# A change to a kernel

A Trainium2 kernel in raw Bass. Each change is traced through the code before it is run; then its result is given, and at the end why.

## The inputs

From the reference program:

~~~python
kernel_name = 'mk_adaln_d1_jaxref_r2_60d3a0'
~~~

The reference program's inputs, by name, type and shape:

~~~text
L0_attn_hidden_states: float32 [1, 8192, 512]
L0_attn_Wq: float32 [512, 512]
L0_attn_bq: float32 [512]
L0_attn_Wk: float32 [512, 512]
L0_attn_bk: float32 [512]
L0_attn_Wv: float32 [512, 512]
L0_attn_bv: float32 [512]
L0_attn_Wo: float32 [512, 512]
L0_attn_bo: float32 [512]
L0_ffn_Wv: float32 [512, 512]
L0_ffn_bv: float32 [512]
L0_ffn_Wg: float32 [8, 512]
L0_ffn_bg: float32 [8]
L0_ffn_Wp: float32 [8, 8, 512]
L0_ffn_alpha: float32 []
L0_ffn_g_r: float32 [8]
L0_ffn_b_r: float32 [8]
L0_ffn_g_c: float32 [8]
L0_ffn_b_c: float32 [8]
L0_ffn_W1: float32 [8, 32, 512]
L0_ffn_b1: float32 [8, 32]
L0_ffn_W2: float32 [8, 512, 32]
L0_ffn_b2: float32 [8, 512]
L0_c: float32 [1, 512]
L0_wmod: float32 [512, 3072]
~~~

## The kernel

This version passes the check below. Parts that the changes do not touch are left out, as marked.

~~~python
from contextlib import ExitStack
import concourse.bass as bass
from concourse import mybir
ALU = mybir.AluOpType
ACT = mybir.ActivationFunctionType
AX = mybir.AxisListType
F32 = mybir.dt.float32
F32R = mybir.dt.float32r
P = 128
D = 512
KB = D // P
HEADS = 16
# ... lines 13 to 32 left out
def f32(ap):
    return ap.bitcast(F32)
# ... lines 35 to 40 left out
def sweep_pairs(step, first, last):
    for j in range(first, last + 1):
        step(j)
def prep_job(i, n):
    return [j for j in PREP.get(i, [])[n:n + 1] if j]
def live(t, tiles):
    return not isinstance(t, int) or 0 <= t < tiles
# ... lines 48 to 55 left out
def build(nc, x, Wq, bq, Wk, bk, Wv, bv, Wo, bo, fWv, fbv, Wg, bg, Wp, alpha, g_r, b_r, g_c, b_c,
# ... lines 57 to 59 left out
    J = T // 2
# ... lines 61 to 68 left out
    with ctx:
        def sb(name, shape, dt=F32, stack=ctx):
            return stack.enter_context(nc.sbuf_tensor(name, shape, dt))
        def sem(name):
            return ctx.enter_context(nc.semaphore(name))
        ps = ctx.enter_context(nc.psum_tensor("ps", [P, 8, D], F32))
# ... lines 75 to 117 left out
        b2st = sb("b2st", [P, 2, D], F32R)
# ... lines 119 to 164 left out
        qTf = sb("qTf", [P, 2, D], F32, late)
        g_hi = sb("g_hi", [P, KB, D], F32R, late)
        g_lo = sb("g_lo", [P, KB, D], F32R, late)
        qT_hi = sb("qT_hi", [P, 2, D], F32R, late)
        qT_lo = sb("qT_lo", [P, 2, D], F32R, late)
# ... lines 170 to 200 left out
        wT_hi = sb("wT_hi", [P, P], F32R, late)
# ... lines 202 to 288 left out
        qz_done = sem("qz_done")
# ... lines 290 to 309 left out
        ex_done = sem("ex_done")
        marked_done = sem("marked_done")
        wn_done = sem("wn_done")
        wsum_done = sem("wsum_done")
        winv_done = sem("winv_done")
        wt_done = sem("wt_done")
        wth_done = sem("wth_done")
        aw_done = sem("aw_done")
        qT_done = sem("qT_done")
        qTh_done = sem("qTh_done")
        qTl_done = sem("qTl_done")
        o_psum = sem("o_psum")
        x1_done = sem("x1_done")
        x2_done = sem("x2_done")
        x2T_psum = sem("x2T_psum")
        x2T_turned = sem("x2T_turned")
        x2_out = [sem("x2_out0"), sem("x2_out1")]
        x2_back = [sem("x2_back0"), sem("x2_back1")]
        x2Th_done = sem("x2Th_done")
        x2Tl_done = sem("x2Tl_done")
        f_psum = sem("f_psum")
        zf_done = sem("zf_done")
        sq_done = sem("sq_done")
        th_done = sem("th_done")
        c2_done = sem("c2_done")
# ... lines 335 to 340 stand in the diff
        fin_done = sem("fin_done")
        stored = [sem("stored0"), sem("stored1")]
        def q_of(j):
            return q_in[:, j % 2 * 2 * D:(j % 2 + 1) * 2 * D]
        def x1_of(j, h):
            return x1[:, (j % 3 * 2 + h) * D:(j % 3 * 2 + h + 1) * D]
        bank_xT = ps[:, 4, :]
        bank_k, bank_q = ps[:, 6, :], ps[:, 7, :]
        bank_qaT, bank_x2T = ps[:, 4, :], ps[:, 5, :]
        def bank_y(h):
            return ps[:, h, :]
        def bank_v(j, h):
            return bank_o(h) if j == J - 1 else bank_y(h)
        FIRST_TURNED, LAST_TURNED = 3, J - 2
        two_aT = ps[:, 4:6, 0:2 * P]
        def by_pe(j):
            return j < FIRST_TURNED or j > LAST_TURNED
        def bank_o(h):
            return ps[:, 2 + 4 * h, :]
        def bank_f(h):
            return ps[:, 3 + 4 * h, 0:C]
        JOBS = ["sa", "bk"]
        BANK = {"sa": 0, "bk": 2}
        K_BANK, Q_BANK = (5, 6, 7, 2), (3, 5, 7, 4)
        for step_jobs in PREP.values():
# ... lines 366 to 379 left out
        def bank_free(eng, j):
# ... lines 381 to 383 left out
            elif before:
# ... lines 385 to 412 left out
        def _(sp):
# ... lines 414 to 512 left out
            sp.wait_ge(qz_done, 1)
# ... lines 514 to 516 left out
            sp.wait_ge(qz_done, 2)
            q_load(3)
            sp.wait_ge(qz_done, 3)
# ... lines 520 to 537 left out
            def step_b(j):
                if live(j + 3, J):
                    sp.wait_ge(qz_done, j + 2)
# ... lines 541 to 544 left out
                if live(j, J) and not by_pe(j):
# ... lines 546 to 553 left out
            sweep_pairs(step_b, 2, J + 1)
# ... lines 555 to 557 left out
        def _(pool):
# ... lines 559 to 573 left out
            nc.gpsimd.memset(raw_cat[:, CG - 1, :], 0.0).then_inc(rows_cleared, 1)
            link(nc.gpsimd.memset(ks_acc[:], 0.0))
            pool.wait_ge(dve_const, 1)
            def step(i, s):
                if live(i + 2, T):
                    wait_count(pool, veps_done, i + 3)
                    nc.gpsimd.tensor_tensor(rstd[:, s:s + 1], veps[:, s:s + 1], neg_half[:, 0:1],
                                            ALU.pow).then_inc(rstd_done, 1)
                if live(i + 1, T):
                    pool.wait_ge(xnh_done, i + 2)
                    pool.wait_ge(xn_done, i + 2)
                    nc.gpsimd.tensor_tensor(moved(xn_lo[:, 1 - s, :], i + 1), kept(xn[:, 1 - s, :], i + 1),
                                            moved(f32(xn_hi[:, 1 - s, :]), i + 1), ALU.subtract).then_inc(xnl_done, 1)
                if live(i, T):
                    pool.wait_ge(kf_done, i + 1)
                    wait_count(pool, ks_done, i)
                    nc.gpsimd.tensor_tensor(ks_acc[:], ks_acc[:], kf[:, s, :], ALU.add).then_inc(ks_done, 1)
            def biased_x(j):
                pool.wait_ge(bx_in, 16 * (j + 1))
                wait_count(pool, x1_done, 2 * (j - 1))
                nc.gpsimd.tensor_tensor(xb[:, j % 2, :, :], xin[:], bo_ga[:].unsqueeze(1).to_broadcast([P, 2, D]),
                                        ALU.add).then_inc(xb_done, 1)
            def q_times_ks(j):
                pool.wait_ge(q_back, 64 * (j + 1))
                wait_count(pool, den_done, j)
                nc.gpsimd.tensor_tensor(qks[:].rearrange("p h (g f) -> p (h g) f", f=P),
# ... lines 600 to 609 stand in the diff
                nc.gpsimd.tensor_tensor(cn[:].rearrange("p h e -> p (h e)"), c2[:].rearrange("p h e -> p (h e)"),
                                        half[:], ALU.pow).then_inc(cn_done, 1)
            def row_scale(j):
                pool.wait_ge(bveps_done, j + 1)
                wait_count(pool, x2_done, 2 * j)
                nc.gpsimd.tensor_tensor(rstd[:], veps[:], neg_half[:, 0:2], ALU.pow).then_inc(brstd_done, 1)
                pool.wait_ge(brstd_done, j + 1)
                nc.gpsimd.tensor_tensor(shift[:], neg_mean[:], rstd[:], ALU.mult).then_inc(shift_done, 1)
            def router_scale(j):
                pool.wait_ge(rve_done, j + 1)
                wait_count(pool, s2_done, j)
                nc.gpsimd.tensor_tensor(rrs[:].rearrange("p h k -> p (h k)"), rve[:], neg_half[:, 0:4],
                                        ALU.pow).then_inc(rrs_done, 1)
            sweep_tiles(step, -2, T - 2)
            pool.wait_ge(weights_ready, 1)
            nc.gpsimd.memset(kvm[:], 0.0).then_inc(kv_cleared, 1)
            biased_x(0)
            step(T - 1, (T - 1) % 2)
            pool.wait_ge(ksq_done, KB)
            q_times_ks(0)
            nc.gpsimd.memset(sx[:], SENTINEL).then_inc(b_cleared, 1)
            nc.gpsimd.memset(top[:], SENTINEL).then_inc(b_cleared, 1)
# ... lines 632 to 638 stand in the diff
            row_scale(1)
            q_times_ks(3)
            probe_norms(0)
# ... lines 642 to 659 stand in the diff
                if live(j + 1, J):
                    biased_x(j + 1)
            sweep_pairs(step_b, 3, J)
        @block.scalar
        def _(act):
            act.wait_ge(c_in, 16)
            nc.scalar.activation(c_col[:, 1, :], c_col[:, 0, :], ACT.Exp, scale=-1.0).then_inc(c_exp, 1)
            def hi_scaled(j, dst, col):
                act.wait_ge(prep_psum, JOB[j] + 1)
                nc.scalar.activation(dst, bank(j)[:, 0:dst.shape[1]], ACT.Copy, scale=col).then_inc(prep_hi, 1)
            def hi_tmp(j, dst):
                act.wait_ge(prep_tmp, TMP[j] + 1)
                nc.scalar.copy(dst, wtmp[:, TMP[j] % 2, :]).then_inc(prep_hi, 1)
            def prepare(i, n):
                for j in prep_job(i, n):
                    b = int(j[-1]) if j[-1].isdigit() else 0
                    if j in ("ga", "gb"):
                        act.wait_ge(prep_psum, JOB[j] + 1)
                        nc.scalar.copy(wtmp[:, 1, :], bank(j)).then_inc(prep_taken, 1)
                    elif j[:2] == "fv":
                        hi_tmp(j, v_hi[:, b, :])
                    elif j[:2] == "w2":
                        hi_tmp(j, w2_hi[:, b, :])
                    elif j[0] == "u":
                        hi_scaled(j, c_hi[:, b, :], cb1_col[:, b:b + 1])
                    elif j == "bc":
                        act.wait_ge(w2_in, 16 * SMALL_LOADS)
                        nc.scalar.activation(al[:, 1:2], al[:, 0:1], ACT.Exp, scale=-1.0).then_inc(al_exp, 1)
            def xT_high(i, s):
# ... lines 689 to 691 left out
                nc.scalar.copy(xT_hi[:, 1 - s, :], bank_xT).then_inc(xTh_done, 1)
            def xn_high(i, s):
# ... lines 694 to 696 left out
                nc.scalar.copy(moved(xn_hi[:, s, :], i), kept(xn[:, s, :], i)).then_inc(xnh_done, 1)
            def evacuate(banks, turn, b, raw_turned, done):
                act.wait_ge(raw_turned, b + 1)
                nc.scalar.copy(turn[b], ps[:, banks[b], :]).then_inc(done, 1)
# ... lines 701 to 719 left out
            for n in range(2):
                nc.scalar.copy(wtmp[:, n, :], ps[:, n, :]).then_inc(rows_kept, 1)
            def step(i, s):
# ... lines 723 to 727 left out
                if live(i, T):
# ... lines 729 to 737 left out
                    wait_count(act, kl_done, i - 1)
                    nc.scalar.copy(k_hi[:, s, :], kf[:, s, :]).then_inc(kh_done, 1)
                if live(i + 1, T):
                    xn_high(i + 1, 1 - s)
                prepare(i, 1)
            sweep_tiles(step, 0, T - 1)
            def x2T_high(j, h):
                t = 2 * j + h
                if j < FIRST_TURNED:
                    act.wait_ge(x2T_psum, t + 1)
                elif by_pe(j):
                    act.wait_ge(x2T_psum, 2 * FIRST_TURNED + h + 1)
                else:
                    act.wait_ge(x2T_turned, 2 * (j - FIRST_TURNED) + h + 1)
                wait_count(act, y_v_done, t - 1)
                nc.scalar.copy(xT_hi[:, h, :], bank_x2T).then_inc(x2Th_done, 1)
            def qT_high(j, h):
                t = 2 * j + h
                act.wait_ge(qT_done, j + 1)
                wait_count(act, o_psum, t - 1)
                wait_count(act, qTl_done, t - 1)
                nc.scalar.copy(qT_hi[:, h, :], qTf[:, h, :]).then_inc(qTh_done, 1)
            def den_plus_eps(j):
                act.wait_ge(den_done, j + 1)
                wait_count(act, zr_done, j)
                nc.scalar.activation(den_eps[:], den[:], ACT.Copy, bias=1e-6).then_inc(deneps_done, 1)
# ... lines 764 to 771 stand in the diff
                nc.scalar.activation(sq[:], zf[:, :, HID:HID + PV], ACT.Square, scale=PD ** -0.5).then_inc(sq_done, 1)
                wait_count(act, hz_done, j)
                nc.scalar.activation(th[:], zf[:, :, 0:HID], ACT.Tanh, scale=0.5).then_inc(th_done, 1)
            def exponentials(j):
                act.wait_ge(sm_done, j + 1)
                wait_count(act, wn_done, j)
                nc.scalar.activation(ex[:], sm[:], ACT.Exp).then_inc(ex_done, 1)
            def deviations(j, h):
                t = 2 * j + h
                act.wait_ge(x1_done, t + 1)
                wait_count(act, shift_done, j)
                nc.scalar.activation(neg_mean[:, h:h + 1], row_sum[:, h:h + 1], ACT.Copy,
                                     scale=-1.0 / D).then_inc(neg_mean_done, 1)
                if j <= FIRST_TURNED:
                    wait_count(act, x2T_psum, t - 1)
                else:
                    act.wait_ge(x2_out[h], 16 * (j - FIRST_TURNED))
                act.wait_ge(neg_mean_done, t + 1)
                nc.scalar.activation(xn[:, h, :], x1_of(j, h), ACT.Square, bias=neg_mean[:, h:h + 1],
                                     accum_out=sq_sum[:, h:h + 1]).then_inc(sq_sum_done, 1)
            def variances_eps(j):
                act.wait_ge(sq_sum_done, 2 * j + 2)
                wait_count(act, brstd_done, j)
                nc.scalar.activation(veps[:], sq_sum[:], ACT.Copy, bias=EPS, scale=1.0 / D).then_inc(bveps_done, 1)
            def normalised(j, h):
                act.wait_ge(shift_done, j + 1)
                dst, src = (xn[:, h, :], x1_of(j, h)) if by_pe(j) else (quarters(xn[:, h, :]), natural(x1_of(j, h)))
                nc.scalar.activation(dst, src, ACT.Identity, bias=shift[:, h:h + 1],
                                     scale=rstd[:, h:h + 1]).then_inc(x2_done, 1)
# ... lines 801 to 806 left out
            den_plus_eps(0)
            qT_high(0, 0)
            qT_high(0, 1)
            for b in range(KB):
                act.wait_ge(prep_psum, JOB[f"g{b}"] + 1)
                nc.scalar.copy(g_hi[:, b, :], bank(f"g{b}")).then_inc(prep_hi, 1)
            den_plus_eps(1)
            qT_high(1, 0)
            deviations(0, 0)
            deviations(0, 1)
            variances_eps(0)
            qT_high(1, 1)
            normalised(0, 0)
            normalised(0, 1)
            x2T_high(0, 0)
            deviations(1, 0)
            x2T_high(0, 1)
            deviations(1, 1)
            variances_eps(1)
            q_exponential(T - 1, 1)
            normalised(1, 0)
            den_plus_eps(2)
            normalised(1, 1)
            functions(0)
            x2T_high(1, 0)
            qT_high(2, 0)
            qT_high(2, 1)
            x2T_high(1, 1)
            exponentials(0)
            den_plus_eps(3)
            deviations(2, 0)
            aT_high(0)
            deviations(2, 1)
            variances_eps(2)
            functions(1)
            normalised(2, 0)
            normalised(2, 1)
            x2T_high(2, 0)
# ... lines 845 to 877 stand in the diff
            steps = [0]
            def link(ins):
                steps[0] += 1
                ins.then_inc(dve_step, 1)
                dve.wait_ge(dve_step, steps[0])
            nc.vector.memset(neg_half[:], -0.5)
            nc.vector.memset(half[:], 0.5)
            nc.vector.memset(b2raw[:], 0.0).then_inc(b2_zeroed, 1)
            nc.vector.memset(ones[:], 1.0).then_inc(dve_const, 1)
            def statistics(i, s):
                dve.wait_ge(x_in[s], landed(i, s))
                nc.vector.bn_stats(stats[:, s, :], xin[:, s, :]).then_inc(stats_done, 1)
                dve.wait_ge(stats_done, i + 1)
            def mean_var(i, s):
                nc.vector.bn_aggr(mv[:, s, :], stats[:, s, :]).then_inc(mv_done, 1)
            def var_eps(i, s):
                dve.wait_ge(mv_done, i + 1)
                nc.vector.tensor_scalar(veps[:, s:s + 1], mv[:, s, 1:2], EPS, None, ALU.add).then_inc(veps_done, 1)
            def normed(i, s):
                dve.wait_ge(rstd_done, i + 1)
                if isinstance(i, int) and i <= 3:
                    wait_count(dve, xTb_done, i - 1)
                else:
                    dve.wait_ge(xn_out[s], bounced(i - 2, s))
                wait_count(dve, xnh_done, i - 1)
                wait_count(dve, xnl_done, i - 1)
                dst, src = (xn[:, s, :], xin[:, s, :]) if i < 2 else (quarters(xn[:, s, :]), natural(xin[:, s, :]))
                nc.vector.tensor_scalar(dst, src, mv[:, s, 0:1], rstd[:, s:s + 1],
                                        ALU.subtract, ALU.mult).then_inc(xn_done, 1)
# ... lines 907 to 911 left out
            def xT_low(i, s):
                dve.wait_ge(xTh_done, i + 1)
                wait_count(dve, q_psum, i - 1)
                nc.vector.tensor_tensor(xT_lo[:, s, :], bank_xT, f32(xT_hi[:, s, :]), ALU.subtract).then_inc(xTl_done, 1)
# ... lines 916 to 938 left out
            def low(j, src, col, hi, lo):
                dve.wait_ge(prep_hi, HI[j] + 1)
                return nc.vector.scalar_tensor_tensor(out=lo, in0=src, scalar=col, in1=f32(hi),
                                                      op0=ALU.mult, op1=ALU.subtract)
# ... lines 943 to 989 left out
            def gate(j, v):
# ... lines 991 to 993 left out
                link(nc.vector.tensor_scalar(sign, sign, 1.0, None, ALU.subtract))
# ... lines 995 to 1011 left out
            def tmp_low(j, lo, hi):
                dve.wait_ge(prep_tmp, TMP[j] + 1)
                dve.wait_ge(prep_hi, HI[j] + 1)
                return nc.vector.tensor_tensor(lo, wtmp[:, TMP[j] % 2, :], f32(hi), ALU.subtract)
            LOGITS = slice(HID + PV, C)
            def prepare(i, n):
                for j in prep_job(i, n):
# ... lines 1019 to 1027 left out
                    if j[:3] == "cat":
# ... lines 1029 to 1034 left out
                        nc.vector.tensor_scalar(catT[:, b, LOGITS], catT[:, b, LOGITS], small[:, 1:2], None,
                                                ALU.subtract).then_inc(cat_done, 1)
# ... lines 1037 to 1057 left out
                    elif j == "bv":
                        taken_by(nc.vector.tensor_tensor(bvp_col[:], bank(j)[:, 0:KB], bv_col, ALU.add), j)
                    elif j == "sb":
                        nc.vector.tensor_copy(sb_col[:], bank(j)[:, 0:KB])
                        taken_by(nc.vector.tensor_scalar(cb1_col[:], bank(j)[:, KB:2 * KB], 1.0, None, ALU.add), j)
                    elif j[:2] == "fv":
                        tmp_low(j, v_lo[:, b, :], v_hi[:, b, :])
                        accumulate(acc_fv[:], bank(j), sb_col[:, b:b + 1], b == 0)
                    elif j[0] == "u":
                        low(j, bank(j)[:, 0:C], cb1_col[:, b:b + 1], c_hi[:, b, :], c_lo[:, b, :])
                        accumulate(acc_c[:], bank(j)[:, 0:C], sb_col[:, b:b + 1], False)
                    elif j == "bc":
# ... lines 1070 to 1073 left out
                        link(nc.vector.tensor_scalar(bcat[:, LOGITS], bcat[:, LOGITS], small[:, 1:2], None, ALU.subtract))
                        taken_by(nc.vector.tensor_tensor(bf_row[:], bank(j)[:, 0:C], bcat[:], ALU.add), j)
                    elif j == "bfv":
                        taken_by(nc.vector.tensor_tensor(b2raw[:], bank(j), b2raw[:], ALU.add), j)
                        link(nc.vector.tensor_tensor(b2raw[:], b2raw[:], gb, ALU.mult))
                        for h in range(2):
                            hi, lo = slice(64 * h, 64 * h + 2 * E), slice(64 * h + 32, 64 * h + 32 + E)
                            nc.vector.tensor_copy(b2st[hi, h, :], b2raw[hi, :])
                            link(nc.vector.tensor_copy(b2st[lo, h, :], b2raw[lo, :]))
                            link(nc.vector.tensor_tensor(b2st[lo, h, :], b2raw[lo, :], f32(b2st[lo, h, :]), ALU.subtract))
# ... lines 1084 to 1094 left out
            def b2_and_value_bias():
                dve.wait_ge(w2_in, 16 * SMALL_LOADS)
                dve.wait_ge(mod2_done, 4 * KB)
                nc.vector.memset(f32(b2st[:]), 0.0)
# ... lines 1099 to 1115 left out
            def step(i, s):
# ... lines 1117 to 1142 left out
                if live(i, T):
# ... lines 1144 to 1152 left out
                    nc.vector.tensor_tensor(k_lo[:, s, :], kf[:, s, :], f32(k_hi[:, s, :]), ALU.subtract).then_inc(kl_done, 1)
# ... lines 1154 to 1166 left out
            def denominators(j):
                dve.wait_ge(qks_done, j + 1)
                wait_count(dve, deneps_done, j)
                nc.vector.tensor_reduce(den[:].rearrange("p h n -> p (h n)"), qks[:].rearrange("p h (n d) -> p (h n) d", d=DH),
                                        AX.X, ALU.add).then_inc(den_done, 1)
            def inverses(j):
                dve.wait_ge(deneps_done, j + 1)
                wait_count(dve, qz_done, j)
                nc.vector.reciprocal(zr[:], den_eps[:]).then_inc(zr_done, 1)
            def scaled_q(j):
                dve.wait_ge(zr_done, j + 1)
                wait_count(dve, qT_done, j)
                nc.vector.tensor_tensor(
                    qz[:].rearrange("p h (n d) -> p (h n) d", d=DH),
                    q_of(j).rearrange("p (n d) -> p n d", d=DH),
                    zr[:].rearrange("p h n -> p (h n)").unsqueeze(2).to_broadcast([P, 2 * HEADS, DH]),
                    ALU.mult).then_inc(qz_done, 1)
            def residual(j, h):
                t = 2 * j + h
                dve.wait_ge(o_psum, t + 1)
                dve.wait_ge(xb_done, j + 1)
                wait_count(dve, neg_mean_done, t - 1)
                nc.vector.scalar_tensor_tensor(out=x1_of(j, h), in0=bank_o(h), scalar=1.0, in1=xb[:, j % 2, h, :],
                                               op0=ALU.mult, op1=ALU.add,
                                               accum_out=row_sum[:, h:h + 1]).then_inc(x1_done, 1)
            def x2T_low(j, h):
                t = 2 * j + h
                dve.wait_ge(x2Th_done, t + 1)
                nc.vector.tensor_tensor(xT_lo[:, h, :], bank_x2T, f32(xT_hi[:, h, :]), ALU.subtract).then_inc(x2Tl_done, 1)
            def turned_x2(j, h):
                dve.wait_ge(x2_back[h], 64 * (j - 2))
                dve.wait_ge(x2Tl_done, 2 * j + h)
                dve.wait_ge(aTl_done, j - 1)
                nc.vector.transpose(bank_x2T.rearrange("p (j g t) -> p g j t", j=KB, g=KB),
                                    x2q[:, h, :].rearrange("p (g j f) -> p g j f", g=KB, j=KB)).then_inc(x2T_turned, 1)
            def qT_low(j, h):
                t = 2 * j + h
                dve.wait_ge(qTh_done, t + 1)
                nc.vector.tensor_tensor(qT_lo[:, h, :], qTf[:, h, :], f32(qT_hi[:, h, :]), ALU.subtract).then_inc(qTl_done, 1)
            def turned_q(j):
                dve.wait_ge(qz_done, j + 1)
                wait_count(dve, qTl_done, 2 * j)
                nc.vector.transpose(qTf[:].rearrange("p h (j g t) -> p h g j t", j=KB, g=KB),
                                    qz[:].rearrange("p h (g j f) -> p h g j f", g=KB, j=KB)).then_inc(qT_done, 1)
            def aT_low(j):
                dve.wait_ge(aTh_done, j + 1)
                nc.vector.tensor_tensor(aT_lo[:], two_aT, f32(aT_hi[:]), ALU.subtract).then_inc(aTl_done, 1)
            def biased(j, h):
                t = 2 * j + h
                dve.wait_ge(f_psum, t + 1)
                wait_count(dve, th_done, j)
                nc.vector.tensor_tensor(zf[:, h, 0:C], bank_f(h), bf_row[:], ALU.add).then_inc(zf_done, 1)
            def probes(j):
                dve.wait_ge(sq_done, j + 1)
                wait_count(dve, cn_done, j)
                nc.vector.tensor_reduce(c2[:].rearrange("p h e -> p (h e)"), sq[:].rearrange("p h (e q) -> p (h e) q", q=PD),
                                        AX.X, ALU.add).then_inc(c2_done, 1)
            def finished(j, h):
                t = 2 * j + h
                dve.wait_ge(y_psum, t + 1)
                if isinstance(j, int) and j == 0:
                    dve.wait_ge(q_out[h], landed(T - 2 + h, h))
                wait_count(dve, stored[h], 16 * j)
                nc.vector.tensor_tensor(out_t[:, h, :], bank_v(j, h),
                                        x1_of(j, h), ALU.add).then_inc(fin_done, 1)
            def gated(j):
                dve.wait_ge(th_done, j + 1)
                nc.vector.scalar_tensor_tensor(out=hz[:], in0=th[:], scalar=1.0, in1=zf[:, :, 0:HID],
                                               op0=ALU.add, op1=ALU.mult).then_inc(hz_done, 1)
            def variances(j):
                dve.wait_ge(cn_done, j + 1)
                nc.vector.tensor_reduce(csum[:], cn[:], AX.X, ALU.add).then_inc(csum_done, 1)
                dve.wait_ge(csum_done, j + 1)
                nc.vector.scalar_tensor_tensor(out=zf[:, :, C:C + E], in0=over(csum[:], [P, 2, E]), scalar=-1.0 / E,
                                               in1=cn[:], op0=ALU.mult, op1=ALU.add).then_inc(cc_done, 1)
                dve.wait_ge(cc_done, j + 1)
                rc = zf[:, :, HID + PV:C + E]
                nc.vector.tensor_tensor(rsq[:].rearrange("p h k e -> p h (k e)"), rc, rc, ALU.mult).then_inc(rsq_done, 1)
                nc.vector.tensor_tensor(rcg[:].rearrange("p h k e -> p h (k e)"), rc,
                                        g_rows.unsqueeze(1).to_broadcast([P, 2, 2 * E]), ALU.mult).then_inc(rcg_done, 1)
                dve.wait_ge(rsq_done, j + 1)
                nc.vector.tensor_reduce(rvar[:], rsq[:].rearrange("p h k e -> p (h k) e"), AX.X, ALU.add).then_inc(rvar_done, 1)
                dve.wait_ge(rvar_done, j + 1)
                nc.vector.tensor_scalar(rve[:], rvar[:], 1.0 / E, EPS, ALU.mult, ALU.add).then_inc(rve_done, 1)
            def scores(j):
                dve.wait_ge(rrs_done, j + 1)
                dve.wait_ge(rcg_done, j + 1)
                nc.vector.tensor_tensor(s2[:], rcg[:], rrs[:].unsqueeze(3).to_broadcast([P, 2, 2, E]),
                                        ALU.mult).then_inc(s2_done, 1)
                dve.wait_ge(s2_done, j + 1)
                nc.vector.tensor_tensor(s3[:], s2[:, :, 0, :], s2[:, :, 1, :], ALU.add).then_inc(s3_done, 1)
                dve.wait_ge(s3_done, j + 1)
                nc.vector.tensor_tensor(sx[:, :, 0:E], s3[:], bias_row.unsqueeze(1).to_broadcast([P, 2, E]),
                                        ALU.add).then_inc(sx_done, 1)
                dve.wait_ge(sx_done, j + 1)
                for h in range(2):
                    nc.vector.max(m8[:, h, :], sx[:, h, 0:E]).then_inc(m8_done, 1)
                dve.wait_ge(m8_done, 2 * j + 2)
                nc.vector.tensor_copy(top[:, :, 0:2], m8[:, :, 0:2]).then_inc(top_done, 1)
                nc.vector.tensor_tensor(sm[:], sx[:, :, 0:E], over(m8[:, :, 0], [P, 2, E]), ALU.subtract).then_inc(sm_done, 1)
                dve.wait_ge(top_done, j + 1)
                for h in range(2):
                    nc.vector.match_replace(marked[:, h, 0:14], top[:, h, :], sx[:, h, 0:14], TAKEN).then_inc(marked_done, 1)
            def weights(j):
                dve.wait_ge(ex_done, j + 1)
                dve.wait_ge(marked_done, 2 * j + 2)
                nc.vector.scalar_tensor_tensor(out=wn[:], in0=marked[:, :, 0:E], scalar=TAKEN, in1=ex[:],
                                               op0=ALU.is_equal, op1=ALU.mult).then_inc(wn_done, 1)
                dve.wait_ge(wn_done, j + 1)
                nc.vector.tensor_reduce(wsum[:], wn[:], AX.X, ALU.add).then_inc(wsum_done, 1)
                dve.wait_ge(wsum_done, j + 1)
                nc.vector.reciprocal(winv[:], wsum[:]).then_inc(winv_done, 1)
                dve.wait_ge(winv_done, j + 1)
                nc.vector.tensor_tensor(wt[:], wn[:], over(winv[:], [P, 2, E]), ALU.mult).then_inc(wt_done, 1)
                dve.wait_ge(wt_done, j + 1)
                dve.wait_ge(hz_done, j + 1)
                wait_count(dve, aT_psum, j)
                ws_pair = ws[:].rearrange("p (h r e) -> p h r e", h=2, r=2)
                nc.vector.tensor_copy(ws_pair[:, :, :, 0:E].bitcast(F32R),
                                      wt[:].unsqueeze(2).to_broadcast([P, 2, 2, E])).then_inc(wth_done, 1)
                nc.vector.tensor_tensor(
                    aw[:].rearrange("p h (e i) -> p h e i", i=INNER),
                    hz[:].rearrange("p h (e i) -> p h e i", i=INNER),
                    wt[:].unsqueeze(3).to_broadcast([P, 2, E, INNER]), ALU.mult)
                dve.wait_ge(wth_done, j + 1)
                nc.vector.tensor_tensor(ws_pair[:, :, 0, E:2 * E], wt[:], ws_pair[:, :, 0, 0:E],
                                        ALU.subtract).then_inc(aw_done, 1)
# ... lines 1294 to 1306 left out
            denominators(0)
            inverses(0)
            full("kv")
            dve.wait_ge(kv_cleared, 1)
            for i in range(KB):
                last = nc.vector.tensor_tensor(kvm[quarter(i), :, quarter(i)],
# ... lines 1313 to 1315 left out
            scaled_q(0)
            turned_q(0)
            denominators(1)
            for b in range(KB):
                j = f"g{b}"
                dve.wait_ge(prep_hi, HI[j] + 1)
                nc.vector.tensor_tensor(g_lo[:, b, :], bank(j), f32(g_hi[:, b, :]), ALU.subtract).then_inc(prep_taken, 1)
            inverses(1)
            scaled_q(1)
            turned_q(1)
            residual(0, 0)
            residual(0, 1)
            qT_low(1, 0)
            q_biased(T - 1, 1)
            qT_low(1, 1)
            residual(1, 0)
            x2T_low(0, 0)
            residual(1, 1)
            x2T_low(0, 1)
            denominators(2)
            biased(0, 0)
            biased(0, 1)
            inverses(2)
            scaled_q(2)
            probes(0)
            gated(0)
            turned_q(2)
            x2T_low(1, 0)
            qT_low(2, 0)
            dve.wait_ge(b_cleared, 3)
            variances(0)
            x2T_low(1, 1)
            qT_low(2, 1)
            scores(0)
            weights(0)
            q_feature(T - 1, 1)
            residual(2, 0)
            denominators(3)
            inverses(3)
            residual(2, 1)
            biased(1, 0)
# ... lines 1357 to 1399 stand in the diff
                if live(j, J) and not by_pe(j):
                    turned_x2(j, 0)
                if live(j, J):
# ... lines 1403 to 1409 stand in the diff
        @block.tensor
        def _(pe):
            pe.wait_ge(dve_const, 1)
            pe.wait_ge(pool_const, 1)
            def three(dst, parts, start, stop, low_ready=None, n_low=0, taken=None, between=None):
                for n, (ah, al_, bh, bl) in enumerate(parts):
                    if taken is not None:
                        pe.wait_ge(prep_taken, TAKE[taken[n]] + 1)
                    nc.tensor.matmul(dst, ah, bh, start=start and n == 0, stop=False)
                    nc.tensor.matmul(dst, ah, bl, start=False, stop=False)
                if between is not None:
                    between()
                if low_ready is not None:
                    pe.wait_ge(low_ready, n_low)
                for n, (ah, al_, bh, bl) in enumerate(parts):
                    last = nc.tensor.matmul(dst, al_, bh, start=False, stop=stop and n == len(parts) - 1)
                return last
            def transposes(j, raw, fb):
                bank_free(pe, j)
                for n in range(KB):
                    last = nc.tensor.transpose(natural(bank(j))[:, :, n, :], raw[:, n, fb * P:(fb + 1) * P], ident[:])
                last.then_inc(prep_psum, 1)
            def sum_rows(j, acc):
                bank_free(pe, j)
                nc.tensor.matmul(bank(j)[:, 0:acc.shape[1]], ones[:], acc, start=True, stop=True).then_inc(prep_psum, 1)
# ... lines 1435 to 1482 left out
            def prepare(i, n):
                for j in prep_job(i, n):
# ... lines 1485 to 1490 left out
                    elif j in SUMS:
                        pe.wait_ge(mod2_done, KB * (SUMS[j] + 1))
                        sum_rows(j, mod2[:, SUMS[j], :])
                    elif j == "bv":
# ... lines 1495 to 1497 left out
                    elif j == "sb":
# ... lines 1499 to 1502 left out
                    elif j[:2] == "fv":
                        pe.wait_ge(fv_in, 16 * KB)
                        transposes(j, raw_fv, b)
                    elif j[0] == "u":
# ... lines 1507 to 1512 left out
                    elif j == "bc":
                        pe.wait_ge(acc_step, SUMMED["u3"] + 1)
                        sum_rows(j, acc_c[:])
                    elif j == "bfv":
# ... lines 1517 to 1571 left out
            pe.wait_ge(prep_taken, TAKE["kv"] + 1)
            for b in range(KB):
                nc.tensor.matmul(bank(f"g{b}"), kvm[:, b, :], woT[:, b, :], start=True, stop=True).then_inc(prep_psum, 1)
            def out_product(j, h, between=None):
                t = 2 * j + h
                pe.wait_ge(qTh_done, t + 1)
                wait_count(pe, x1_done, t - 1)
                three(bank_o(h), [(qT_hi[:, h, b * P:(b + 1) * P], qT_lo[:, h, b * P:(b + 1) * P],
                                g_hi[:, b, :], g_lo[:, b, :]) for b in range(KB)], True, True,
                      qTl_done, t + 1, ["g0", "g1", "g2", "g3"] if t == 0 else None, between).then_inc(o_psum, 1)
            def x2_blocks(h):
                return [(xT_hi[:, h, b * P:(b + 1) * P], xT_lo[:, h, b * P:(b + 1) * P]) for b in range(KB)]
            def fused_product(j, h):
                t = 2 * j + h
                pe.wait_ge(x2Th_done, t + 1)
                wait_count(pe, zf_done, t - 1)
                three(bank_f(h), [(*a, c_hi[:, b, :], c_lo[:, b, :]) for b, a in enumerate(x2_blocks(h))],
                      True, True, x2Tl_done, t + 1).then_inc(f_psum, 1)
            def value_product(j, h):
                t = 2 * j + h
                if j == J - 1:
                    pe.wait_ge(x1_done, t + 1)
                else:
                    wait_count(pe, fin_done, t - 1)
                three(bank_v(j, h), [(*a, v_hi[:, b, :], v_lo[:, b, :]) for b, a in enumerate(x2_blocks(h))],
                      True, False).then_inc(y_v_done, 1)
# ... lines 1598 to 1607 stand in the diff
                    last = nc.tensor.transpose(dst[:, blk], src[:, blk], ident[:])
                return last
            def turn_hidden(j):
                pe.wait_ge(aw_done, j + 1)
                wait_count(pe, aTl_done, j)
                pe.wait_ge(x2Tl_done, min(2 * j + 4, T))
                nc.tensor.transpose(bank_qaT[:, 2 * P:3 * P], ws[:], ident[:])
                turn(bank_qaT, aw[:, 0, :], 2)
                turn(bank_x2T, aw[:, 1, :], 2).then_inc(aT_psum, 1)
            def turn_x2(j, h):
                t = 2 * j + h
                pe.wait_ge(x2_done, t + 1)
                wait_count(pe, x2Tl_done, t)
                wait_count(pe, aTl_done, j - 1)
                turn(bank_x2T, xn[:, h, :], KB).then_inc(x2T_psum, 1)
            out_product(0, 0)
            out_product(0, 1)
            out_product(1, 0)
            out_product(1, 1, lambda: turn_x2(0, 0))
            turn_x2(0, 1)
            pe.wait_ge(zq_done, T)
            fused_product(0, 0)
            fused_product(0, 1)
            value_product(0, 0)
            turn_x2(1, 0)
            value_product(0, 1)
            turn_x2(1, 1)
            def step_b(j):
# ... lines 1636 to 1644 left out
                if live(j, J) and by_pe(j):
                    turn_x2(j, 0)
                value_product(j - 1, 1)
                if live(j, J) and by_pe(j):
                    turn_x2(j, 1)
            sweep_pairs(step_b, 2, J - 1)
# ... lines 1651 to 1682 left out
~~~

## The check

Each version is built for the chip and then run in the instruction-level simulator with its race detector on. The run must end, and the outputs must be finite and agree with the reference within bounds. A version can fail by a data race, a semaphore race, a deadlock, NaN or inf, wrong values, a read of memory that it has not written, or a refusal by the build. The simulator fills memory that was never written with NaN and refuses most reads of bytes that still belong to an earlier tile.

## Change 1, to the kernel above

~~~diff
--- before.py
+++ after.py
@@ -335,6 +335,7 @@
         cn_done = sem("cn_done")
         aT_psum = sem("aT_psum")
         aTh_done = sem("aTh_done")
+        wTh_done = sem("wTh_done")
         aTl_done = sem("aTl_done")
         y_v_done = sem("y_v_done")
         y_psum = sem("y_psum")
@@ -600,10 +601,9 @@
                                         q_of(j).rearrange("p (n f) -> p n f", f=P),
                                         ks_q[:].unsqueeze(1).to_broadcast([P, 2 * KB, P]),
                                         ALU.mult).then_inc(qks_done, 1)
-            def queries_low(j):
-                for h in range(2):
-                    pool.wait_ge(qTh_done, 2 * j + h + 1)
-                    nc.gpsimd.tensor_tensor(qT_lo[:, h, :], qTf[:, h, :], f32(qT_hi[:, h, :]), ALU.subtract).then_inc(qTl_done, 1)
+            def queries_low(j, h):
+                pool.wait_ge(qTh_done, 2 * j + h + 1)
+                nc.gpsimd.tensor_tensor(qT_lo[:, h, :], qTf[:, h, :], f32(qT_hi[:, h, :]), ALU.subtract).then_inc(qTl_done, 1)
             def probe_norms(j):
                 pool.wait_ge(c2_done, j + 1)
                 wait_count(pool, cc_done, j)
@@ -632,7 +632,8 @@
             nc.gpsimd.memset(ws[:], 0.0).then_inc(b_cleared, 1)
             q_times_ks(1)
             biased_x(1)
-            queries_low(0)
+            queries_low(0, 0)
+            queries_low(0, 1)
             row_scale(0)
             q_times_ks(2)
             biased_x(2)
@@ -642,18 +643,21 @@
             router_scale(0)
             pool.wait_ge(aw_done, 1)
             q_times_ks(4)
+            biased_x(3)
             row_scale(2)
             probe_norms(1)
             router_scale(1)
-            biased_x(3)
-            queries_low(3)
             def step_b(j):
                 if live(j + 2, J):
-                    pool.wait_ge(aw_done, j - 1)
+                    pool.wait_ge(qz_done if j == 3 else aw_done, 5 if j == 3 else j - 1)
                     q_times_ks(j + 2)
                 if live(j + 1, J):
-                    queries_low(j + 1)
-                if live(j, J):
+                    queries_low(j + 1, 0)
+                if live(j, J) and j > 3:
+                    row_scale(j)
+                if live(j + 1, J):
+                    queries_low(j + 1, 1)
+                if j == 3:
                     row_scale(j)
                 probe_norms(j - 1)
                 router_scale(j - 1)
@@ -764,8 +768,8 @@
             def aT_high(j):
                 act.wait_ge(aT_psum, j + 1)
                 wait_count(act, y_psum, 2 * j)
-                nc.scalar.copy(wT_hi[:], bank_qaT[:, 2 * P:3 * P])
                 nc.scalar.copy(aT_hi[:], two_aT).then_inc(aTh_done, 1)
+                nc.scalar.copy(wT_hi[:], bank_qaT[:, 2 * P:3 * P]).then_inc(wTh_done, 1)
             def functions(j):
                 act.wait_ge(zf_done, 2 * j + 2)
                 wait_count(act, c2_done, j)
@@ -845,33 +849,45 @@
             qT_high(3, 0)
             qT_high(3, 1)
             den_plus_eps(4)
+            x2T_high(2, 1)
             exponentials(1)
-            x2T_high(2, 1)
+            deviations(3, 0)
+            aT_high(1)
+            deviations(3, 1)
+            variances_eps(3)
+            qT_high(4, 0)
+            qT_high(4, 1)
+            functions(2)
+            den_plus_eps(5)
+            normalised(3, 0)
+            normalised(3, 1)
+            x2T_high(3, 0)
+            exponentials(2)
             def step_b(j):
-                if j > 3 and live(j + 1, J):
+                if live(j + 1, J):
                     qT_high(j + 1, 0)
                 if live(j, J):
                     deviations(j, 0)
-                if j > 3:
-                    x2T_high(j - 1, 1)
-                if j == 3:
-                    qT_high(4, 0)
+                x2T_high(j - 1, 1)
                 if live(j + 1, J):
                     qT_high(j + 1, 1)
                 if live(j, J):
                     deviations(j, 1)
                     variances_eps(j)
-                aT_high(j - 2)
+                if live(j, J):
+                    aT_high(j - 2)
                 if live(j + 2, J):
                     den_plus_eps(j + 2)
+                if live(j, J):
+                    normalised(j, 0)
                 functions(j - 1)
                 if live(j, J):
-                    normalised(j, 0)
                     normalised(j, 1)
-                if live(j, J):
                     x2T_high(j, 0)
+                else:
+                    aT_high(j - 2)
                 exponentials(j - 1)
-            sweep_pairs(step_b, 3, J)
+            sweep_pairs(step_b, 4, J)
             aT_high(J - 1)
         @block.vector
         def _(dve):
@@ -1357,43 +1373,66 @@
             aT_low(0)
             biased(1, 1)
             probes(1)
+            finished(0, 0)
             gated(1)
-            finished(0, 0)
             scaled_q(3)
             finished(0, 1)
             turned_q(3)
             variances(1)
             x2T_low(2, 0)
             denominators(4)
+            qT_low(3, 0)
             scores(1)
+            qT_low(3, 1)
             weights(1)
+            x2T_low(2, 1)
             inverses(4)
-            x2T_low(2, 1)
+            residual(3, 0)
+            scaled_q(4)
+            residual(3, 1)
+            turned_q(4)
+            aT_low(1)
+            biased(2, 0)
+            biased(2, 1)
+            finished(1, 0)
+            probes(2)
+            denominators(5)
+            finished(1, 1)
+            gated(2)
+            inverses(5)
+            scaled_q(5)
+            variances(2)
+            turned_q(5)
+            scores(2)
+            turned_x2(3, 0)
+            weights(2)
+            x2T_low(3, 0)
             def step_b(j):
                 if live(j, J):
                     residual(j, 0)
-                if j == 3:
-                    scaled_q(4)
-                    turned_q(4)
-                elif not by_pe(j - 1):
+                if not by_pe(j - 1):
                     turned_x2(j - 1, 1)
                 if live(j, J):
                     residual(j, 1)
-                if j > 3:
-                    x2T_low(j - 1, 1)
+                x2T_low(j - 1, 1)
                 if live(j + 2, J):
                     denominators(j + 2)
                 biased(j - 1, 0)
-                aT_low(j - 2)
+                if live(j, J):
+                    aT_low(j - 2)
                 if live(j + 2, J):
                     inverses(j + 2)
                 biased(j - 1, 1)
                 probes(j - 1)
                 gated(j - 1)
-                finished(j - 2, 0)
+                if not live(j, J):
+                    aT_low(j - 2)
+                if live(j, J):
+                    finished(j - 2, 0)
                 if live(j + 2, J):
                     scaled_q(j + 2)
-                finished(j - 2, 1)
+                if live(j, J):
+                    finished(j - 2, 1)
                 variances(j - 1)
                 if live(j + 2, J):
                     turned_q(j + 2)
@@ -1403,7 +1442,9 @@
                     x2T_low(j, 0)
                 scores(j - 1)
                 weights(j - 1)
-            sweep_pairs(step_b, 3, J)
+            sweep_pairs(step_b, 4, J)
+            finished(J - 2, 0)
+            finished(J - 2, 1)
             aT_low(J - 1)
             finished(J - 1, 0)
             finished(J - 1, 1)
@@ -1598,10 +1639,12 @@
             def expert_product(j, h):
                 t = 2 * j + h
                 pe.wait_ge(aTh_done, j + 1)
-                nc.tensor.matmul(bank_v(j, h), wT_hi[:], b2st[:, h, :], start=False, stop=False)
+                def b2_product():
+                    pe.wait_ge(wTh_done, j + 1)
+                    nc.tensor.matmul(bank_v(j, h), wT_hi[:], b2st[:, h, :], start=False, stop=False)
                 three(bank_v(j, h), [(aT_hi[:, h, b * P:(b + 1) * P], aT_lo[:, h, b * P:(b + 1) * P],
                                    w2_hi[:, b, :], w2_lo[:, b, :]) for b in range(2)], False, True,
-                      aTl_done, j + 1).then_inc(y_psum, 1)
+                      aTl_done, j + 1, between=b2_product).then_inc(y_psum, 1)
             def turn(dst, src, n):
                 for b in range(n):
                     blk = slice(b * P, (b + 1) * P)
~~~

### Trace

1. The hunks in order.
 - New semaphore `wTh_done`.
 - Pool `queries_low` is split by h. It touches `qT_lo`, `qTf`, `qT_hi` and `qTl_done`.
 - Pool: `biased_x(3)` goes earlier, `queries_low(3)` is removed, `step_b(3)` waits `qz_done` 5, and `row_scale(j)` goes between the two halves of `queries_low(j + 1)`.
 - ACT `aT_high`: `aT_hi` (banks 4 and 5) is copied first with `aTh_done`, then `wT_hi` (bank 4, columns 256..383) with `wTh_done`.
 - ACT: step 3 is written out, the sweep starts at 4, and at j = J `aT_high(J-2)` follows `functions(J-1)`.
 - DVE: `qT_low(3, h)` is added, step 3 is written out, and at j = J `aT_low(J-2)` and `finished(J-2)` move later.
 - PE: the `wT_hi` matmul becomes `between`, behind `wTh_done`.

2. Can `qTl_done`, raised by two engines, be met by the wrong increment? Pool does pair 0, DVE pairs 1, 2 and 3, Pool 4 onward. Pool's `queries_low(4, 0)` needs `qTh_done` 9. `qT_high(4, 0)` needs `qT_done` 5, so `turned_q(4)`, whose `wait_count(dve, qTl_done, 2 * j)` is 8. All DVE increments have landed by then. At 0 to 1, `turned_q(1)` waits 2. Closed.

3. Does Pool's early `biased_x(3)` block? It needs `bx_in` 64 and `x1_done` 4. The x load lies in omitted SP lines. If it sits behind `qz_done` 4, it needs `scaled_q(3)`, which follows `finished(0, 0)` and `biased(1, 1)`. Neither needs `row_scale(2)`: expert(0, 0) and (0, 1) must stand before `value_product(1, 1)`, which waits `fin_done` 2. As `turn_x2(2, 0)` is printed immediately before that product, the experts stand before it too. No cycle is visible.

4. DVE, second half of step 2. `qT_low(3, 0)` needs `qT_high(3, 0)`, which needs `turned_q(3)`, earlier on DVE. `weights(1)` needs `exponentials(1)`, on ACT behind `x2T_high(2, 1)`. That one needs `x2T_psum` 6, hence `x2Tl_done` 5 (`x2T_low(2, 0)`, earlier), `aTl_done` 1 (earlier) and `y_v_done` 4. `scores(1)` needs `router_scale(1)`, which no longer has `queries_low(3)` near it. No cycle.

5. Step 3 written out. ACT `deviations(3, 0)` needs `x1_done` 7 from `residual(3, 0)`, with `neg_mean_done` 5 and `xb_done` 4 met earlier. `aT_high(1)` needs `aT_psum` 2, from `aw_done` 2 and `x2Tl_done` 6, both ahead on DVE. `qT_high(4, 0)` needs `turned_q(4)`, behind `residual(3, 1)`, which needs only `o_psum` 8. `functions(2)` needs `zf_done` 6, while DVE has `aT_low(1)` first, satisfied by `aT_high(1)`.

6. `den_plus_eps(5)` precedes `normalised(3, 0)` and needs `denominators(5)`, behind `finished(1, 0)` and `probes(2)`. The former needs `y_psum` 3 and the store of pair 0, issued in omitted SP lines; nothing printed makes either depend on `normalised(3)`. Then `inverses(5)`, `variances(2)` (via `probe_norms(2)`) and `scores(2)` follow. `turned_x2(3, 0)` needs `x2_back` 64 and feeds `x2T_high(3, 0)`; after that `exponentials(2)` feeds `weights(2)`. DVE has these in the same direction. Closed as far as printed.

7. A middle trip, j = 4. ACT `qT_high(5, 0)` needs `qT_done` 6 (`turned_q(5)` done) and `o_psum` 9. Pool takes `queries_low(5, 0)`, then `row_scale(4)` needs `bveps_done` 5, after ACT's `qT_high(5, 1)`, which needs `qTl_done` 10 from pair 4 only. `queries_low(5, 1)` follows; `turned_q(6)` needs `qTl_done` 12, later on DVE. `normalised(4, 0)` before `functions(3)` needs only `shift_done` 5. No cycle.

8. `x1` slots. `residual(3)` reuses slot 0 after `finished(0, 1)`; `residual(4)` reuses slot 1 after `finished(1, 1)`. At j = J no residual follows, so nothing overwrites the slots that the late `finished(J-2)` reads.

9. The tail. `aT_low(J-2)` now follows `biased(J-1, 1)`, so `fused_product(J-1, 1)` must stand before `expert_product(J-2, 0)` on PE. The PE tail is left out, so this stays undecided. `value_product(J-1)` waits only `x1_done`, so it needs no `finished(J-2)`.

10. `wT_hi`: is it written before it is read? `b2_product` waits `wTh_done` j + 1. Is it overwritten early? `aT_high(j)` waits `y_psum` 2j, whose increment sits on the last low matmul, behind `b2_product`. The matmul still accumulates with `start=False` after the value group's start, so the order of addends alone changes. Closed.

11. Can `turn_hidden(j + 1)` overwrite bank 4 while ACT still reads it for `wT_hi`? `aTl_done` no longer covers that copy. The wait `aw_done` j + 2 does: `weights(j + 1)` waits `ex_done` j + 2, and `exponentials(j + 1)` is behind `aT_high(j)` on ACT in every stretch, including j + 1 = J-1. The Trainium skill's "PSUM — Partial Sum Buffer" page calls ScalarE's queue strict FIFO. Closed.

12. What about DVE on bank 4 at that moment? `aT_low(j)` does `dve.wait_ge(aTh_done, j + 1)` and reads `two_aT = ps[:, 4:6, 0:2 * P]`. ACT, having raised `aTh_done` on the `aT_hi` copy, next issues `nc.scalar.copy(wT_hi[:], bank_qaT[:, 2 * P:3 * P])`, a read of bank 4 over all 128 partitions. Before the change the `wT_hi` read came ahead of the increment, so both ACT reads were over when DVE started. Now nothing makes `aT_low` wait `wTh_done`, and nothing makes the copy wait `aTl_done`.

13. Disjoint columns do not help. The same PSUM page states that a ScalarE read with a VectorE read on one bank × quadrant raises `PSUM_COLLISION`, disjoint columns included, with colliding readers mostly getting wrong data. When DVE is already parked at `aTh_done`, as is likely at `aT_low(J-1)` or `aT_low(1)`, both reads start together. The finding stands: an unordered pair on one bank for every j. There is no write between them, so a detector that only pairs a write with another access would not report it. Whether the one used here counts two reads is not stated.

14. Weighing. No cycle or bad semaphore was found in the printed lines; the omitted PE tail is a smaller risk. The bank 4 overlap of ACT and DVE is present from `aT_low(0)` on and breaks the chip's bank rule. The forecast is a PSUM bank conflict, reported as a data race, with real doubt because both accesses are reads.

Verdict before the run: it fails with a data race (chance of passing: 45 in 100).

### Result

The version failed with a data race.

~~~text
PsumBankConflict: PSUM bank conflict (core 0): DVE READ(ps) and the earlier Activation READ(ps) both use PSUM bank 4, partitions 0-31, and nothing orders them: the earlier instruction is Activation instruction #521 and engine DVE is only synchronized with Activation instructions through #520.
Prior Instruction I-4479 : ACT TensorCopy out=[dt.float32r@wT_hi_set:[[128, 128], [1, 128]]] in=[dt.float32@ps_set+2304:[[4096, 128], [1, 128]]]  update:S[wTh_done]++1
Current Instruction I-8444 : DVE TensorTensor wait:S[aTh_done]>=1 out=[dt.float32r@aT_lo_set:[[512, 128], [1, 512]]] in=[dt.float32@ps_set+2048:[[4096, 128], [512, 2], [1, 256]], dt.float32@aT_hi_set:[[512, 128], [1, 512]]] op=AluOpType.subtract  update:S[aTl_done]++1
~~~

## Trying a fix

Step 12 found it: instruction #521 (I-4479) is the `wT_hi` copy, reading bank 4; `aT_low` (I-8444) waits only `aTh_done`, so DVE is synchronized through #520. The repair can put that read before `aT_low`; a DVE wait on `wTh_done` keeps PE's early start.

~~~diff
--- before.py
+++ after.py
@@ -1227,4 +1227,5 @@
             def aT_low(j):
                 dve.wait_ge(aTh_done, j + 1)
+                dve.wait_ge(wTh_done, j + 1)
                 nc.vector.tensor_tensor(aT_lo[:], two_aT, f32(aT_hi[:]), ALU.subtract).then_inc(aTl_done, 1)
             def biased(j, h):
~~~

Both ACT reads now end before `aT_low` touches banks 4 and 5, and `aTl_done` again covers the `wT_hi` copy for `turn_hidden`. The copy has no wait between it and the `aT_hi` copy, so no cycle arises; counts match at j + 1. The next `wTh_done` increment comes after `aTl_done` j + 1. The run stopped at `aT_low(0)`, so a later fault, above all in the left-out PE tail, may still be hidden. Chance of passing: 82 in 100.

The patched version passed the check.

The run confirms that the added wait orders the bank 4 reads and that no later fault shows in the simulator, the left-out PE tail included; it was not run on a chip. The patch cures the fault. It gives up the overlap of `aT_low` with the `wT_hi` copy. PE's low products already stood behind that copy, through the wait in `b2_product`; they now also wait for an `aT_low` that starts only after it. The high products keep their earlier release on `aTh_done`, with `b2_product` between.

## Why change 1 failed

The rule goes by bank and partitions, not by bytes: the Trainium skill's "PSUM — Partial Sum Buffer" page keeps two engines off one bank × quadrant even when both read, and names mostly wrong data for colliding readers on a chip. Before the change the one increment of `aTh_done` stood behind both copies in ACT's strict FIFO, so the single wait in `aT_low` covered both reads.

The trace in hindsight. The forecast was right, by the true cause. Steps 12 and 13 decided it.

Step 1 is false for j = 3, where `row_scale(3)` comes after both halves of `queries_low(4)`; it goes between the halves only for j > 3. Step 5 is false in saying that `residual(3, 1)` needs only `o_psum` 8: it also waits `xb_done` 4 and `neg_mean_done` 6, which `biased_x(3)` and `deviations(2, 1)` raise earlier, so no cycle comes of it.

The open doubt of step 13, whether the detector counts two reads, is settled: it does, as the message names READ and READ. Steps 3, 6 and 9 rested on left-out SP and PE lines; the patched version keeps every move of the change and ran to the end in the simulator, so the cycle doubts close there. In it `aTl_done` again covers the `wT_hi` copy, which step 11 had to order by way of `aw_done`.

To carry over. When a PSUM read is moved behind the semaphore increment that releases another engine, check whether that engine then touches the same bank in the same 32-partition quadrant with nothing else to order the two, even at other columns and even if it only reads.
